# Mamba block, expert-gated rotary attention and feed-forward layer over eight sequences

A Trainium2 kernel in Tile, and a series of changes to it. Each change is traced through the code, then its result is given.

For each of eight sequences, `mamba(b)` runs a convolution, a selective scan and the expert gates. The `Pair` objects then run attention two heads at a time, and `feed_forward(b)` finishes the layer. The two generators are interleaved with the pair loop by `_Order`, a heap of due times against a model clock that `pe(us)` advances; that heap fixes the code order of the instructions on PE, DVE, Activation and Pool. Large activations share the tag `big` (4 KiB per slot), smaller ones `half`, and matmul results go through three two-bank `mm` tiles and one `sum` tile in PSUM. Residual rows, gates and scan inputs that are needed later or broadcast go through the DRAM tiles `x1_d`, `go_d` and `bc_d`, and Tile's dependencies order every reader behind the writer that precedes it in the code.

## The inputs

The reference program's inputs, by name, type and shape:

~~~text
L0_attn_x: float32 [8, 512, 256]
L0_attn_in_proj_w: float32 [1024, 256]
L0_attn_conv_w: float32 [512, 1, 4]
L0_attn_conv_b: float32 [512]
L0_attn_x_proj_w: float32 [33, 512]
L0_attn_dt_proj_w: float32 [512, 1]
L0_attn_dt_proj_b: float32 [512]
L0_attn_A_log: float32 [512, 16]
L0_attn_D: float32 [512]
L0_attn_out_proj_w: float32 [256, 512]
L0_ffn_Wq: float32 [16, 256, 64]
L0_ffn_Wk: float32 [16, 256, 64]
L0_ffn_Wv: float32 [16, 8, 256, 64]
L0_ffn_Wo: float32 [16, 8, 64, 256]
L0_ffn_Wsel_v: float32 [16, 8, 256]
L0_ffn_Wsel_o: float32 [16, 8, 256]
L0_ffn_ln1_g: float32 [256]
L0_ffn_ln1_b: float32 [256]
L0_ffn_ln2_g: float32 [256]
L0_ffn_ln2_b: float32 [256]
L0_ffn_W1: float32 [256, 1024]
L0_ffn_b1: float32 [1024]
L0_ffn_W2: float32 [1024, 256]
L0_ffn_b2: float32 [256]
~~~

## The kernel

This version passes the check below.

~~~python
import heapq
from contextlib import ExitStack
import concourse.bass as bass
import concourse.tile as tile
from concourse import mybir
from concourse._compat import with_exitstack
from concourse.masks import make_identity
F32 = mybir.dt.float32
AF = mybir.ActivationFunctionType
ALU = mybir.AluOpType
AX = mybir.AxisListType
PSUM = bass.MemoryType.PSUM
P = 128
B, S, D = 8, 512, 256
ND = D // P
NT = S // P
DI, NS, KC = 512, 16, 4
NC = DI // P
NG = 2
H, HP, E, F = 16, 64, 8, 1024
NF = F // P
NROT, BASE = 32, 10000.0
EPS = 1e-5
X0 = 6.5
S0 = 0.99849881774
FAR = 1e30
STEP = 9.6
MANUAL = {mybir.EngineType.PE, mybir.EngineType.DVE, mybir.EngineType.Activation, mybir.EngineType.Pool}
CW, CB, DTB, DD, AL = 0, 4, 5, 6, 7
NCH = AL + NS
class _Norm:
    def __init__(self, nc, const, pool):
        self.nc, self.pool = nc, pool
        self.power = const.tile([P, NT], F32, name="minus_half")
        nc.gpsimd.memset(self.power, -0.5)
    def __call__(self, out, rows):
        nc, n = self.nc, len(rows)
        st = self.pool.tile([P, n, 6], F32, tag="ln_st", name="ln_st")
        mv = self.pool.tile([P, n, 2], F32, tag="ln_mv", name="ln_mv")
        rs = self.pool.tile([P, n], F32, tag="ln_rs", name="ln_rs")
        for i, r in enumerate(rows):
            nc.vector.bn_stats(st[:, i, :], r)
            nc.vector.bn_aggr(mv[:, i, :], st[:, i, :])
            yield 0.7
        nc.vector.tensor_scalar(rs, mv[:, :, 1], EPS, None, ALU.add)
        nc.gpsimd.tensor_tensor(rs, rs, self.power[:, :n], ALU.pow)
        yield 2.2
        for i, r in enumerate(rows):
            nc.vector.tensor_scalar(
                out[:, i, :], r, mv[:, i, 0:1], rs[:, i : i + 1], ALU.subtract, ALU.mult
            )
            yield 0.7
class _Order:
    def __init__(self):
        self.now, self.n, self.queue = 0.0, 0, []
    def pe(self, us):
        self.now += us
    def after(self, us, do):
        heapq.heappush(self.queue, (self.now + us, self.n, do))
        self.n += 1
    def start(self, parts, us=0.0):
        def go():
            wait = next(parts, None)
            if wait is not None:
                self.after(wait, go)
        self.after(us, go)
    def run(self, until=None):
        while self.queue and (self.queue[0][0] <= self.now if until is None else not until()):
            at, _, do = heapq.heappop(self.queue)
            self.now = max(self.now, at)
            do()
@with_exitstack
def kernel_body(
    ctx: ExitStack,
    tc: tile.TileContext,
    x: bass.AP,
    m_in: bass.AP,
    m_chan: bass.AP,
    m_x: bass.AP,
    m_dt: bass.AP,
    m_out: bass.AP,
    wqk: bass.AP,
    wv: bass.AP,
    wo: bass.AP,
    wsel: bass.AP,
    w1: bass.AP,
    b1: bass.AP,
    w2: bass.AP,
    rows: bass.AP,
    rope: bass.AP,
    turn: bass.AP,
    out: bass.AP,
):
    nc = tc.nc
    const = ctx.enter_context(tc.tile_pool(name="const", bufs=1))
    small = ctx.enter_context(tc.tile_pool(name="small", bufs=4))
    ident = const.tile([P, P], F32, name="ident")
    make_identity(nc, ident)
    norm = _Norm(nc, const, small)
    args = (x, m_in, m_chan, m_x, m_dt, m_out, wqk, wv, wo, wsel, w1, b1, w2, rows, rope, turn)
    _layers(tc, ident, norm, *args, out)
def _layers(
    tc, ident, norm, x, m_in, m_chan, m_x, m_dt, m_out, wqk, wv, wo, wsel, w1, b1, w2, rows, rope,
    turn, out,
):
    nc = tc.nc
    with ExitStack() as ctx:
        pool = lambda name, bufs, **kw: ctx.enter_context(tc.tile_pool(name=name, bufs=bufs, **kw))
        const = pool("const1", 1)
        wpool = pool("weights", 2)
        seq = pool("seq", 2)
        big = pool("big", 6)
        half = pool("half", 5)
        work = pool("work", 2)
        one = pool("one", 1)
        step = pool("step", 2)
        small = pool("small1", 4)
        psum = pool("psum", 3, space=PSUM)
        psum_a = pool("psum_a", 1, space=PSUM)
        x1_d = [tc.dram_tile([P, NT, D], F32, name=f"x1_d_{b}") for b in range(B)]
        go_d = [tc.dram_tile([H * E, S], F32, name=f"go_d_{b}") for b in range(B)]
        bc_d = [tc.dram_tile([2 * NS + 1, S], F32, name=f"bc_d_{b}") for b in range(B)]
        wqk_d = [tc.dram_tile([P, 2, ND, P], F32, name=f"wqk_d_{i}") for i in range(H // 2)]
        chan = const.tile([P, NC, NCH], F32, name="chan")
        nc.sync.dma_start(out=chan, in_=m_chan)
        w_x = const.tile([P, NC, 2 * NS + 1], F32, name="w_x")
        nc.sync.dma_start(out=w_x, in_=m_x)
        w_dt = const.tile([P, NC], F32, name="w_dt")
        nc.sync.dma_start(out=w_dt, in_=m_dt.rearrange("o (m p) -> p (o m)", p=P))
        decay = const.tile([P, NC, NS], F32, name="decay")
        nc.scalar.activation(decay, chan[:, :, AL : AL + NS], AF.Exp)
        nc.vector.tensor_scalar(decay, decay, -1.0, None, ALU.mult)
        w_sel = const.tile([P, ND, 2 * H * E], F32, name="w_sel")
        nc.sync.dma_start(out=w_sel, in_=wsel)
        angle = const.tile([P, 2, 1, S], F32, name="angle")
        nc.sync.dma_start(out=angle[:, :, 0, :], in_=rope)
        half_turn = const.tile([P, P], F32, name="half_turn")
        nc.sync.dma_start(out=half_turn, in_=turn)
        b1_t = const.tile([P, NF], F32, name="b1_t")
        nc.sync.dma_start(out=b1_t, in_=b1)
        rows_t = const.tile([P, 5, D], F32, name="rows_t")
        nc.sync.dma_start(
            out=rows_t.rearrange("p r d -> p (r d)"), in_=rows.to_broadcast([P, 5 * D])
        )
        g1, o1, g2, o2, b2_t = (rows_t[:, i : i + 1, :].to_broadcast([P, NT, D]) for i in range(5))
        order = const.tile([P, E], F32, name="order")
        for e in range(E):
            nc.gpsimd.memset(order[:, e : e + 1], float(E - e))
        def scale_queries():
            for i in range(H // 2):
                w = wpool.tile([P, 2, ND, P], F32, tag="wqk", name=f"wqk_s_{i}")
                nc.sync.dma_start(out=w, in_=wqk[i])
                nc.vector.tensor_scalar(w[:, 0], w[:, 0], HP**-0.5, None, ALU.mult)
                nc.sync.dma_start(out=wqk_d[i], in_=w)
        def banks(name):
            return psum.tile([P, 2, S], F32, tag="mm", name=name)
        def to_features(to, frm, name):
            ps = banks(f"ps_tr_{name}")
            for c in range(ND):
                for t in range(NT):
                    nc.tensor.transpose(ps[:, c, bass.ts(t, P)], frm[:, t, bass.ts(c, P)], ident)
            nc.scalar.copy(to, ps)
        das = [const.tile([P, NG, S], F32, name=f"da_{i}") for i in range(2)]
        for da in das:
            nc.gpsimd.memset(da[:, :, 0:1], 0.0)
        n = NT * 2 * H
        state = {}
        order_of = _Order()
        pe, after = order_of.pe, order_of.after
        def mamba(b):
            xin = big.tile([P, NT, D], F32, tag="big", name=f"xin_{b}")
            nc.sync.dma_start(out=xin, in_=x[b].rearrange("(t p) d -> p t d", p=P))
            xn = big.tile([P, NT, D], F32, tag="big", name=f"xn_m_{b}")
            yield 0.1
            yield from norm(xn, [xin[:, t, :] for t in range(NT)])
            xt = one.tile([P, ND, S], F32, tag="xt_m", name=f"xt_m_{b}")
            to_features(xt, xn, f"m_{b}")
            pe(1.05)
            yield 1.5
            def project(m):
                w = wpool.tile([P, ND, 2 * P], F32, tag="w_m", name=f"w_in_{b}_{m}")
                nc.sync.dma_start(out=w, in_=m_in[:, :, m * P : (m + 2) * P])
                ps = banks(f"ps_in_{b}_{m}")
                for i in range(2):
                    for c in range(ND):
                        nc.tensor.matmul(
                            ps[:, i, :], lhsT=w[:, c, bass.ts(i, P)], rhs=xt[:, c, :],
                            start=(c == 0), stop=(c == ND - 1),
                        )
                pe(3.42)
                return ps
            xc = one.tile([P, NC, S], F32, tag="xc", name=f"xc_{b}")
            raw = []
            for m in range(0, NC, 2):
                ps = project(m)
                raw.append(big.tile([P, 2, S], F32, tag="big", name=f"raw_{b}_{m}"))
                nc.scalar.copy(raw[-1], ps)
                yield 1.5
            for m in range(NC):
                src, to = raw[m // 2][:, m % 2, :], xc[:, m, :]
                tap = lambda k: chan[:, m, CW + k : CW + k + 1]
                nc.vector.tensor_scalar(
                    to, src, tap(KC - 1), chan[:, m, CB : CB + 1], ALU.mult, ALU.add
                )
                for k in range(KC - 1):
                    yield 0.8
                    late = KC - 1 - k
                    nc.vector.scalar_tensor_tensor(
                        to[:, late:], src[:, : S - late], tap(k), to[:, late:], ALU.mult, ALU.add
                    )
                yield 0.8
            nc.scalar.activation(xc, xc, AF.Silu)
            yield 4.0
            px = banks(f"ps_x_{b}")
            for m in range(NC):
                nc.tensor.matmul(
                    px[: 2 * NS + 1, 0, :], lhsT=w_x[:, m, :], rhs=xc[:, m, :],
                    start=(m == 0), stop=(m == NC - 1),
                )
            pe(3.42)
            bcd = half.tile([2 * NS + 1, S], F32, tag="half", name=f"bcd_{b}")
            nc.scalar.copy(bcd, px[: 2 * NS + 1, 0, :])
            nc.sync.dma_start(out=bc_d[b], in_=bcd)
            row = half.tile([P, S], F32, tag="half", name=f"row_{b}")
            nc.sync.dma_start(
                out=row, in_=bc_d[b][2 * NS : 2 * NS + 1, :].to_broadcast([P, S])
            )
            yield 8.0
            dt = one.tile([P, NC, S], F32, tag="dt", name=f"dt_{b}")
            dtx = one.tile([P, NC, S], F32, tag="dtx", name=f"dtx_{b}")
            us, lns = [], []
            for m in range(0, NC, 2):
                u = big.tile([P, 2, S], F32, tag="big", name=f"u_{b}_{m}")
                for i in range(2):
                    v = dict(scale=w_dt[:, m + i : m + i + 1], bias=chan[:, m + i, DTB : DTB + 1])
                    nc.scalar.activation(u[:, i, :], row, AF.Abs, **v)
                    nc.scalar.activation(dt[:, m + i, :], row, AF.Relu, **v)
                    yield 1.4
                nc.scalar.activation(u, u, AF.Exp, scale=-1.0)
                us.append(u)
                yield 1.1
            for m in range(0, NC, 2):
                lns.append(big.tile([P, 2, S], F32, tag="big", name=f"ln_{b}_{m}"))
                nc.scalar.activation(lns[-1], us[m // 2], AF.Ln, bias=1.0)
            yield 2.5
            for m in range(0, NC, 2):
                two, u, ln = slice(m, m + 2), us[m // 2], lns[m // 2]
                w = big.tile([P, 2, S], F32, tag="big", name=f"w_{b}_{m}")
                nc.vector.tensor_scalar(w, u, 1.0, 1.0, ALU.add, ALU.subtract)
                yield 1.2
                nc.vector.tensor_tensor(u, u, w, ALU.subtract)
                yield 1.2
                nc.vector.tensor_tensor(ln, ln, u, ALU.add)
                yield 1.2
                nc.vector.tensor_tensor(dt[:, two], dt[:, two], ln, ALU.add)
                yield 1.2
                nc.vector.tensor_tensor(dtx[:, two], dt[:, two], xc[:, two], ALU.mult)
                yield 1.2
                for i in range(2):
                    nc.scalar.mul(xc[:, m + i, :], xc[:, m + i, :], chan[:, m + i, DD : DD + 1])
            def decays(k):
                g, m = k // NC * NG, k % NC
                for j in range(NG):
                    nc.scalar.activation(
                        das[k % 2][:, j, 1:S], dt[:, m, 1:S], AF.Exp,
                        scale=decay[:, m, g + j : g + j + 1],
                    )
            def add(k, h, j):
                nc.gpsimd.dma_start(out=xc[:, k % NC, :], in_=h[:, j, :], accum_op=ALU.add)
            scanning.add(b)
            steps = NS // NG * NC
            decays(0)
            hs = {}
            for k in range(steps):
                g, m = k // NC * NG, k % NC
                if m == 0:
                    bt = step.tile([P, NG, S], F32, tag="bt", name=f"bt_{b}_{g}")
                    ct = step.tile([P, NG, S], F32, tag="ct", name=f"ct_{b}_{g}")
                    for to, r in ((bt, g), (ct, NS + g)):
                        nc.sync.dma_start(
                            out=to.rearrange("p n s -> p (n s)"),
                            in_=bc_d[b][r : r + NG, :].rearrange("n s -> (n s)").unsqueeze(0)
                            .to_broadcast([P, NG * S]),
                        )
                h = hs[k] = step.tile([P, NG, S], F32, tag="h", bufs=4, name=f"h_{b}_{k}")
                nc.vector.tensor_tensor(
                    h, bt, dtx[:, m : m + 1, :].to_broadcast([P, NG, S]), ALU.mult
                )
                if k:
                    add(k - 1, hs[k - 1], 0)
                if k > 1:
                    add(k - 2, hs.pop(k - 2), 1)
                yield STEP * 0.3
                flat = h.rearrange("p n s -> p (n s)")
                nc.vector.tensor_tensor_scan(
                    flat, das[k % 2].rearrange("p n s -> p (n s)"), flat, 0.0, ALU.mult, ALU.add
                )
                if k + 1 < steps:
                    decays(k + 1)
                yield STEP * 0.4
                nc.vector.tensor_tensor(h, h, ct, ALU.mult)
                yield STEP * 0.3
            add(steps - 1, hs[steps - 1], 0)
            add(steps - 2, hs[steps - 2], 1)
            add(steps - 1, hs[steps - 1], 1)
            sz = []
            for m in range(0, NC, 2):
                ps = project(NC + m)
                sz.append(big.tile([P, 2, S], F32, tag="big", name=f"sz_{b}_{m}"))
                nc.scalar.activation(sz[-1], ps, AF.Silu)
                yield 1.5
            xin = big.tile([P, NT, D], F32, tag="big", name=f"xin_1_{b}")
            nc.sync.dma_start(out=xin, in_=x[b].rearrange("(t p) d -> p t d", p=P))
            yield 3.0
            for m in range(0, NC, 2):
                nc.vector.tensor_tensor(xc[:, m : m + 2], xc[:, m : m + 2], sz[m // 2], ALU.mult)
                yield 1.3
            w = []
            for m in range(0, NC, 2):
                w.append(wpool.tile([P, 2, D], F32, tag="w_m", name=f"w_out_{b}_{m}"))
                nc.sync.dma_start(out=w[-1], in_=m_out[:, m : m + 2, :])
            po = banks(f"ps_out_{b}").rearrange("p a (t d) -> p (a t) d", d=D)
            for t in range(NT):
                for m in range(NC):
                    nc.tensor.matmul(
                        po[:, t, :], lhsT=xc[:, m, bass.ts(t, P)], rhs=w[m // 2][:, m % 2, :],
                        start=(m == 0), stop=(m == NC - 1),
                    )
                pe(1.71)
                if t == 1:
                    yield 0.0
            x1 = big.tile([P, NT, D], F32, tag="big", name=f"x1_{b}")
            nc.scalar.copy(x1, po)
            yield 1.2
            yield from norm(x1, [x1[:, t, :] for t in range(NT)])
            nc.vector.tensor_tensor(x1, x1, xin, ALU.add)
            nc.sync.dma_start(out=x1_d[b], in_=x1)
            yield 1.3
            xn = big.tile([P, NT, D], F32, tag="big", name=f"xn_{b}")
            yield from norm(xn, [x1[:, t, :] for t in range(NT)])
            yield 0.5
            xt = seq.tile([P, ND, S], F32, tag="xt", name=f"xt_{b}")
            to_features(xt, xn, f"g_{b}")
            pe(1.05)
            yield 2.0
            key = big.tile([P, n, E], F32, tag="big", name=f"key_{b}")
            s = big.tile([P, n, E], F32, tag="big", name=f"s_{b}")
            ps = banks(f"ps_sel_{b}")
            for t in range(NT):
                for c in range(ND):
                    nc.tensor.matmul(
                        ps[:, t // 2, bass.ts(t % 2, 2 * H * E)], lhsT=xt[:, c, bass.ts(t, P)],
                        rhs=w_sel[:, c, :], start=(c == 0), stop=(c == ND - 1),
                    )
            pe(3.42)
            flat = ps.rearrange("p a (n e) -> p (a n) e", e=E)
            nc.vector.tensor_scalar(key, flat, X0, None, ALU.min)
            nc.scalar.activation(s, flat, AF.Exp, scale=-1.0)
            yield 1.5
            nc.vector.tensor_scalar(s, s, 1.0, None, ALU.add)
            yield 1.2
            gv = seq.tile([P, NT, H, E], F32, tag="gv", name=f"gv_{b}")
            gt = half.tile([P, NT, H, E], F32, tag="half", name=f"gt_{b}")
            which = "p (t g h) e -> p t g h e"
            for g, to in ((0, gv), (1, gt)):
                mine = lambda tile: tile.rearrange(which, t=NT, g=2)[:, :, g]
                sg, kg = mine(s), mine(key)
                nc.vector.reciprocal(sg, sg)
                yield 3.3
                a = half.tile([P, NT, H, E], F32, tag="half", name=f"a_{b}_{g}")
                nc.vector.tensor_scalar(a, sg, S0, 0.0, ALU.subtract, ALU.max)
                yield 0.7
                nc.vector.scalar_tensor_tensor(kg, a, 16.0, kg, ALU.mult, ALU.add)
                yield 0.7
                for k in range(2):
                    hit = half.tile([P, NT, H, E], F32, tag="half", name=f"hit_{b}_{g}_{k}")
                    top = small.tile([P, NT, H], F32, tag="top", bufs=1, name=f"top_{b}_{g}_{k}")
                    wide = top.unsqueeze(3).to_broadcast([P, NT, H, E])
                    nc.vector.tensor_reduce(top, kg, AX.X, ALU.max)
                    yield 0.7
                    nc.vector.tensor_tensor(hit, kg, wide, ALU.is_equal)
                    yield 0.7
                    nc.vector.tensor_tensor(
                        hit, hit, order.unsqueeze(1).unsqueeze(1).to_broadcast([P, NT, H, E]),
                        ALU.mult,
                    )
                    yield 0.7
                    nc.vector.tensor_reduce(top, hit, AX.X, ALU.max)
                    yield 0.7
                    nc.vector.tensor_tensor(hit, hit, wide, ALU.is_equal)
                    yield 0.7
                    if k == 0:
                        nc.vector.scalar_tensor_tensor(kg, hit, -FAR, kg, ALU.mult, ALU.add)
                        yield 0.7
                        nc.vector.tensor_tensor(to, sg, hit, ALU.mult)
                    else:
                        nc.vector.tensor_tensor(hit, sg, hit, ALU.mult)
                        yield 0.7
                        nc.vector.tensor_tensor(to, to, hit, ALU.add)
                    yield 0.7
                if g == 0:
                    state[b] = xt, gv
            yield 1.0
            ps = banks(f"ps_go_{b}")
            for t in range(NT):
                nc.tensor.transpose(
                    ps[:, 0, bass.ts(t, P)], gt[:, t].rearrange("p h e -> p (h e)"), ident
                )
            pe(0.6)
            go = half.tile([P, S], F32, tag="half", name=f"go_{b}")
            nc.scalar.copy(go, ps[:, 0, :])
            nc.sync.dma_start(out=go_d[b], in_=go)
            gated.add(b)
        class Pair:
            def __init__(self, b, pair):
                self.b, self.pair, self.id = b, pair, f"{b}_{pair}"
                self.xt, self.gv = state[b]
                self.p, self.og = {}, {}
            def project(self):
                w = wpool.tile([P, 2, ND, P], F32, tag="wqk", name=f"wqk_{self.id}")
                nc.sync.dma_start(out=w, in_=wqk_d[self.pair])
                ps = banks(f"ps_qk_{self.id}")
                for i in range(2):
                    for c in range(ND):
                        nc.tensor.matmul(
                            ps[:, i, :], lhsT=w[:, i, c, :], rhs=self.xt[:, c, :],
                            start=(c == 0), stop=(c == ND - 1),
                        )
                pe(3.42)
                self.sin = work.tile([P, 2, S], F32, tag="p", name=f"sin_{self.id}")
                nc.vector.tensor_tensor(
                    self.sin, ps, angle[:, 1].to_broadcast([P, 2, S]), ALU.mult
                )
                self.qk = one.tile([P, 2, S], F32, tag="qk", name=f"qk_{self.id}")
                nc.vector.tensor_tensor(
                    self.qk, ps, angle[:, 0].to_broadcast([P, 2, S]), ALU.mult
                )
            def rotate(self):
                pr = banks(f"ps_turn_{self.id}")
                for i in range(2):
                    nc.tensor.matmul(
                        pr[:, i, :], lhsT=half_turn, rhs=self.sin[:, i, :], start=True, stop=True
                    )
                pe(1.71)
                nc.vector.tensor_tensor(self.qk, self.qk, pr, ALU.add)
            def scores(self, t):
                if t == 0:
                    self.pt = one.tile([P, 2, NT, S], F32, tag="pt", name=f"pt_{self.id}")
                ps = banks(f"ps_s_{self.id}_{t}")
                for j in range(2):
                    feats = slice(j * HP, j * HP + HP)
                    nc.tensor.matmul(
                        ps[:, j, :], lhsT=self.qk[feats, 0, bass.ts(t, P)], rhs=self.qk[feats, 1, :],
                        start=True, stop=True,
                    )
                pe(1.13)
                low = small.tile([P, 2], F32, tag="low", name=f"low_{self.id}_{t}")
                nc.vector.tensor_reduce(low, ps, AX.X, ALU.max, negate=True)
                p = self.p[t] = work.tile([P, 2, S], F32, tag="p", name=f"p_{self.id}_{t}")
                total = small.tile([P, 2], F32, tag="total", name=f"total_{self.id}_{t}")
                def exponentials():
                    for j in range(2):
                        nc.scalar.activation(
                            p[:, j, :], ps[:, j, :], AF.Exp, bias=low[:, j : j + 1],
                            accum_out=total[:, j : j + 1],
                        )
                def scaled():
                    nc.vector.reciprocal(total, total)
                    for j in range(2):
                        nc.scalar.mul(p[:, j, :], p[:, j, :], total[:, j : j + 1])
                after(1.3, exponentials)
                after(3.4, scaled)
            def turn_over(self, t):
                pp = banks(f"ps_pt_{self.id}_{t}")
                for j in range(2):
                    for i in range(NT):
                        nc.tensor.transpose(
                            pp[:, j, bass.ts(i, P)], self.p[t][:, j, bass.ts(i, P)], ident
                        )
                pe(1.05)
                nc.scalar.copy(
                    self.pt[:, :, :, bass.ts(t, P)], pp.rearrange("p j (i q) -> p j i q", q=P)
                )
            def values(self, k):
                if k == 0:
                    self.v = one.tile([P, 2, NT, HP], F32, tag="v", name=f"v_{self.id}")
                j, t = k // 2, k % 2 * 2
                if t == 0:
                    self.wv = wpool.tile([P, ND, E * HP], F32, tag="wv", name=f"wv_{self.id}_{j}")
                    nc.sync.dma_start(out=self.wv, in_=wv[2 * self.pair + j])
                ps = banks(f"ps_v_{self.id}_{k}")
                for i in range(2):
                    for c in range(ND):
                        nc.tensor.matmul(
                            ps[:, i, :], lhsT=self.xt[:, c, bass.ts(t + i, P)],
                            rhs=self.wv[:, c, :], start=(c == 0), stop=(c == ND - 1),
                        )
                pe(3.42)
                ve = work.tile([P, 2, E, HP], F32, tag="ve", name=f"ve_{self.id}_{k}")
                gate = self.gv[:, t : t + 2, 2 * self.pair + j, :]
                nc.vector.tensor_tensor(
                    ve, ps.rearrange("p a (e i) -> p a e i", i=HP),
                    gate.unsqueeze(3).to_broadcast([P, 2, E, HP]), ALU.mult,
                )
                nc.gpsimd.tensor_tensor(ve[:, :, 0:4], ve[:, :, 0:4], ve[:, :, 4:8], ALU.add)
                nc.gpsimd.tensor_tensor(ve[:, :, 0:2], ve[:, :, 0:2], ve[:, :, 2:4], ALU.add)
                nc.gpsimd.tensor_tensor(
                    self.v[:, j, t : t + 2, :], ve[:, :, 0], ve[:, :, 1], ALU.add
                )
            def attend(self):
                po = banks(f"ps_o_{self.id}")
                for t in range(NT):
                    for j in range(2):
                        nc.tensor.matmul(
                            po[j * HP : j * HP + HP, 0, :], lhsT=self.v[:, j, t, :],
                            rhs=self.pt[:, j, t, :], start=(t == 0), stop=(t == NT - 1),
                        )
                pe(4.4)
                self.o = one.tile([P, 1, S], F32, tag="o", name=f"o_{self.id}")
                nc.scalar.copy(self.o, po[:, 0:1, :])
                after(0.8, lambda: self.weigh(0))
                after(2.0, lambda: self.weigh(1))
            def weigh(self, q):
                gb = wpool.tile([P, 2, S], F32, tag="gb", name=f"gb_{self.id}_{q}")
                for j in range(2):
                    r = (2 * self.pair + j) * E + 2 * q
                    nc.sync.dma_start(
                        out=gb[j * HP : j * HP + HP].rearrange("p e s -> p (e s)"),
                        in_=go_d[self.b][r : r + 2, :].rearrange("e s -> (e s)")
                        .unsqueeze(0).to_broadcast([HP, 2 * S]),
                    )
                og = self.og[q] = work.tile([P, 2, S], F32, tag="og", name=f"og_{self.id}_{q}")
                nc.vector.tensor_tensor(og, self.o.to_broadcast([P, 2, S]), gb, ALU.mult)
            def add_output(self, k):
                if self.pair == 0 and k == 0:
                    sums[self.b] = psum_a.tile([P, ND, S], F32, tag="sum", name=f"ps_a_{self.b}")
                pa, q, i = sums[self.b], k // 2, k % 2
                if i == 0:
                    w = self.wo = wpool.tile(
                        [P, 2, D], F32, tag="wo", bufs=3, name=f"wo_{self.id}_{q}"
                    )
                    for j in range(2):
                        nc.sync.dma_start(
                            out=w[j * HP : j * HP + HP],
                            in_=wo[2 * self.pair + j][:, q, :].rearrange("(i p) d -> p i d", i=2),
                        )
                for c in range(ND):
                    nc.tensor.matmul(
                        pa[:, c, :], lhsT=self.wo[:, i, bass.ts(c, P)], rhs=self.og[q][:, i, :],
                        start=(self.pair == 0 and k == 0),
                        stop=(self.pair == H // 2 - 1 and k == E - 1),
                    )
                pe(1.71)
                if i == 1 and q + 2 < E // 2:
                    self.weigh(q + 2)
        def feed_forward(b, pa):
            xt, _ = state.pop(b)
            acc = big.tile([P, ND, S], F32, tag="big", name=f"acc_{b}")
            nc.vector.tensor_tensor(acc, xt, pa, ALU.add)
            yield 2.0
            while b + 2 < B and b + 2 not in scanning:
                yield 2.0
            ps = banks(f"ps_acc_{b}")
            ps = ps.rearrange("p a (t d) -> p (a t) d", d=D)
            for t in range(NT):
                for c in range(ND):
                    nc.tensor.transpose(ps[:, t, bass.ts(c, P)], acc[:, c, bass.ts(t, P)], ident)
            pe(1.05)
            y = big.tile([P, NT, D], F32, tag="big", name=f"y_{b}")
            nc.scalar.copy(y, ps)
            yield 2.0
            slow = 2.0
            for wait in norm(y, [y[:, t, :] for t in range(NT)]):
                yield wait * slow
            nc.vector.tensor_tensor(y, y, g1, ALU.mult)
            yield 1.3 * slow
            nc.vector.tensor_tensor(y, y, o1, ALU.add)
            yield 1.3 * slow
            yt = big.tile([P, ND, S], F32, tag="big", name=f"yt_{b}")
            to_features(yt, y, f"f_{b}")
            pe(1.05)
            yield 2.0
            nc.vector.tensor_tensor(y, y, b2_t, ALU.add)
            for k in range(2):
                w = big.tile([P, ND, F // 2], F32, tag="big", name=f"w1_{b}_{k}")
                nc.sync.dma_start(out=w, in_=w1[:, :, k * F // 2 : (k + 1) * F // 2])
                hid = []
                for f in range(0, NF // 2, 2):
                    ps = banks(f"ps_f1_{b}_{k}_{f}")
                    h = big.tile([P, 2, S], F32, tag="big", name=f"hid_{b}_{k}_{f}")
                    for i in range(2):
                        at = k * NF // 2 + f + i
                        for c in range(ND):
                            nc.tensor.matmul(
                                ps[:, i, :], lhsT=w[:, c, bass.ts(f + i, P)], rhs=yt[:, c, :],
                                start=(c == 0), stop=(c == ND - 1),
                            )
                        pe(1.71)
                        nc.scalar.activation(
                            h[:, i, :], ps[:, i, :], AF.Relu, bias=b1_t[:, at : at + 1]
                        )
                    hid.append(h)
                    yield 6.0
                w = big.tile([P, NF // 2, D], F32, tag="big", name=f"w2_{b}_{k}")
                nc.sync.dma_start(out=w, in_=w2[:, k * NF // 2 : (k + 1) * NF // 2, :])
                ps = banks(f"ps_f2_{b}_{k}").rearrange("p a (t d) -> p (a t) d", d=D)
                for t in range(NT):
                    for f in range(NF // 2):
                        nc.tensor.matmul(
                            ps[:, t, :], lhsT=hid[f // 2][:, f % 2, bass.ts(t, P)], rhs=w[:, f, :],
                            start=(f == 0), stop=(f == NF // 2 - 1),
                        )
                    pe(1.71)
                    if t == 1:
                        yield 0.0
                nc.vector.tensor_tensor(y, y, ps, ALU.add)
                yield 6.0
            z = big.tile([P, NT, D], F32, tag="big", name=f"z_{b}")
            x1 = big.tile([P, NT, D], F32, tag="big", name=f"x1_f_{b}")
            nc.sync.dma_start(out=x1, in_=x1_d[b])
            for wait in norm(z, [y[:, t, :] for t in range(NT)]):
                yield wait * slow
            nc.vector.tensor_tensor(z, z, g2, ALU.mult)
            yield 1.3 * slow
            nc.vector.tensor_tensor(z, z, o2, ALU.add)
            yield 1.3 * slow
            for wait in norm(z, [z[:, t, :] for t in range(NT)]):
                yield wait * slow
            nc.vector.tensor_tensor(z, z, x1, ALU.add)
            nc.sync.dma_start(out=out[b].rearrange("(t p) d -> p t d", p=P), in_=z)
        sums, gated, scanning = {}, set(), set()
        def ahead(n):
            for part in (
                n.project, "v0", n.rotate, 0, 1, "s0", "v1", "s1", 2, 3, "t0", "s2", "v2", "t1",
                "s3", 4, 5, "v3", "t2", 6, "t3", 7,
            ):
                if isinstance(part, int):
                    if last:
                        last.add_output(part)
                elif isinstance(part, str):
                    {"v": n.values, "s": n.scores, "t": n.turn_over}[part[0]](int(part[1]))
                else:
                    part()
                order_of.run()
        last = None
        with tc.manual_schedule(engines=MANUAL):
            order_of.start(mamba(0))
            order_of.run(lambda: 0 in gated)
            scale_queries()
            for b in range(B):
                if b + 1 < B:
                    order_of.start(mamba(b + 1))
                for pair in range(H // 2):
                    now = Pair(b, pair)
                    ahead(now)
                    if pair == 0 and b:
                        order_of.start(feed_forward(b - 1, sums[b - 1]))
                    now.attend()
                    order_of.run()
                    last = now
                if b + 1 < B:
                    order_of.run(lambda: b + 1 in state)
            order_of.run(lambda: 1 in last.og)
            for k in range(E):
                last.add_output(k)
                order_of.run()
            order_of.start(feed_forward(B - 1, sums[B - 1]))
            order_of.run(lambda: not order_of.queue)
def _constants(np):
    half = NROT // 2
    inv = np.float32(BASE) ** (-np.arange(half, dtype=np.float32) / np.float32(half))
    ang = inv[:, None] * np.arange(S, dtype=np.float32)[None, :]
    cos, sin = np.ones((HP, S), np.float32), np.zeros((HP, S), np.float32)
    cos[:NROT] = np.tile(np.cos(ang), (2, 1))
    sin[:NROT] = np.tile(np.sin(ang), (2, 1))
    rope = np.stack([np.tile(cos, (2, 1)), np.tile(sin, (2, 1))], 1)
    turn = np.zeros((P, P), np.float32)
    for h in range(2):
        for i in range(half):
            a, b = h * HP + i, h * HP + half + i
            turn[b, a] = -1.0
            turn[a, b] = 1.0
    return rope, turn
def _laid_out(np, v):
    v = {k: np.asarray(a) for k, a in v.items()}
    m = {k[len("L0_attn_"):]: a for k, a in v.items() if k.startswith("L0_attn_")}
    f = {k[len("L0_ffn_"):]: a for k, a in v.items() if k.startswith("L0_ffn_")}
    def blocks(a):
        return np.moveaxis(a.reshape(-1, P, *a.shape[1:]), 0, 1)
    chan = np.concatenate(
        [m["conv_w"][:, 0, :]] + [m[k][:, None] for k in ("conv_b", "dt_proj_b", "D")] + [m["A_log"]], 1
    )
    x_rows = np.concatenate([m["x_proj_w"][1:], m["x_proj_w"][:1]], 0)
    qk = np.stack([f["Wq"], f["Wk"]], 0).reshape(2, H // 2, 2, ND, P, HP)
    qk = qk.transpose(1, 4, 0, 3, 2, 5).reshape(H // 2, P, 2, ND, P)
    wv = f["Wv"].reshape(H, E, ND, P, HP).transpose(0, 3, 2, 1, 4).reshape(H, P, ND, E * HP)
    wo = f["Wo"].reshape(H, E // 2, P, D).transpose(0, 2, 1, 3)
    sel = np.stack([f["Wsel_v"], f["Wsel_o"]], 0).reshape(2 * H * E, D)
    rope, turn = _constants(np)
    return {
        "x": m["x"],
        "m_in": blocks(m["in_proj_w"].T),
        "m_chan": blocks(chan),
        "m_x": blocks(x_rows.T),
        "m_dt": m["dt_proj_w"].reshape(1, DI),
        "m_out": blocks(m["out_proj_w"].T),
        "wqk": qk,
        "wv": wv,
        "wo": wo,
        "wsel": blocks(sel.T),
        "w1": blocks(f["W1"]),
        "b1": blocks(f["b1"]),
        "w2": blocks(f["W2"]),
        "rows": np.concatenate([f[k] for k in ("ln1_g", "ln1_b", "ln2_g", "ln2_b", "b2")])[None],
        "rope": rope,
        "turn": turn,
    }
def kernel(**inputs):
    import numpy as np
    import concourse.bacc as bacc
    from concourse.bass_utils import run_bass_kernel_spmd
    nc = bacc.Bacc("TRN2", target_bir_lowering=False, num_devices=1)
    arrays, args = {}, []
    for name, a in _laid_out(np, inputs).items():
        a = np.ascontiguousarray(a)
        arrays[f"in_{name}_dram"] = a
        dt = mybir.dt.from_np(a.dtype)
        args.append(nc.dram_tensor(f"in_{name}_dram", a.shape, dt, kind="ExternalInput").ap())
    args.append(nc.dram_tensor("out_dram", (B, S, D), F32, kind="ExternalOutput").ap())
    with tile.TileContext(nc) as tc:
        kernel_body(tc, *args)
    r = run_bass_kernel_spmd(nc, [arrays], core_ids=[0])
    return r.results[0]["out_dram"]
~~~

## The check

Each version is built for the chip and then run in the instruction-level simulator with its race detector on. The run must end, and the outputs must be finite and agree with the reference within bounds. A version can fail by a data race (a PSUM bank conflict among them), a semaphore race, a deadlock, NaN or inf, wrong values, a read of memory that it has not written, or a refusal by the build. The simulator fills memory that was never written with NaN and refuses most reads of bytes that still belong to an earlier tile. Tile gives a tile its slot at its first write; tiles of one tag take their slots in the order in which the code first writes them, while other ready work may be reordered; a deadlock over slots is found when the kernel is built.

## Change 1, to the kernel above

~~~diff
--- before.py
+++ after.py
@@ -93,7 +93,7 @@
 ):
     nc = tc.nc
     const = ctx.enter_context(tc.tile_pool(name="const", bufs=1))
-    small = ctx.enter_context(tc.tile_pool(name="small", bufs=4))
+    small = ctx.enter_context(tc.tile_pool(name="small", bufs=3))
     ident = const.tile([P, P], F32, name="ident")
     make_identity(nc, ident)
     norm = _Norm(nc, const, small)
@@ -109,7 +109,7 @@
         const = pool("const1", 1)
         wpool = pool("weights", 2)
         seq = pool("seq", 2)
-        big = pool("big", 6)
+        big = pool("big", 7)
         half = pool("half", 5)
         work = pool("work", 2)
         one = pool("one", 1)
~~~

The change reduces the `small` pool that `_Norm` draws from to three slots per tag and raises the `big` pool from six slots to seven. Two things are to be checked: whether three slots each of `ln_st`, `ln_mv` and `ln_rs` cover the norms that are interleaved, and whether all pools together, with the added `big` slot, fit in a partition of SBUF.

Norms are stepped by `mamba(b + 1)` and `feed_forward(b - 1)`, each through one `norm` at a time. What `mamba(b)` still does after `state[b] = xt, gv` contains no norm. At most two each of `ln_st`, `ln_mv` and `ln_rs` are live, so three slots cover them.

Per partition, `const` takes 0.53 KiB, `small` 3 x 160 B = 0.47, and `const1` 20.75, of which `das` is 8, `rows_t` 5 and `angle` 4. Then come `weights` 30, `seq` 12, `big` 7 x 4 = 28, `half` 10, `work` 24 and `one` 52. That is 177.75 KiB. The next pool is `step`: `bt` and `ct` with 2 x 4 each and `h` with 4 x 4, together 32 KiB.

The Trainium skill's page "SBUF — State Buffer" leaves about 208 KiB of a partition once the DMA-descriptor scratch is taken from 224. After 177.75 there remain 30.25, less than 32. The dropped `small` slot returns 160 B while the added `big` slot costs 4096, so `step` cannot be placed.

Verdict: the build refuses it.

Result: the version was refused by the build.

~~~text
ValueError: Not enough space for pool "step" with 32 kb per partition, max_allocated=0 in MemoryType.SB. There was 30.09375 kb per partition left
  Pool allocated at kernel.py:108
  line 731, in kernel: kernel_body(tc, *args)
~~~

## Change 2, to the kernel above

This one passes the check and is taken as given; a later change starts from it.

~~~diff
--- before.py
+++ after.py
@@ -55,15 +55,20 @@
         self.now, self.n, self.queue = 0.0, 0, []
     def pe(self, us):
         self.now += us
+    def at(self, time, do):
+        heapq.heappush(self.queue, (time, self.n, do))
+        self.n += 1
     def after(self, us, do):
-        heapq.heappush(self.queue, (self.now + us, self.n, do))
-        self.n += 1
+        self.at(self.now + us, do)
     def start(self, parts, us=0.0):
+        due = [self.now + us]
         def go():
+            begin = self.now
             wait = next(parts, None)
             if wait is not None:
-                self.after(wait, go)
-        self.after(us, go)
+                due[0] += wait + self.now - begin
+                self.at(due[0], go)
+        self.at(due[0], go)
     def run(self, until=None):
         while self.queue and (self.queue[0][0] <= self.now if until is None else not until()):
             at, _, do = heapq.heappop(self.queue)
@@ -93,7 +98,7 @@
 ):
     nc = tc.nc
     const = ctx.enter_context(tc.tile_pool(name="const", bufs=1))
-    small = ctx.enter_context(tc.tile_pool(name="small", bufs=4))
+    small = ctx.enter_context(tc.tile_pool(name="small", bufs=3))
     ident = const.tile([P, P], F32, name="ident")
     make_identity(nc, ident)
     norm = _Norm(nc, const, small)
~~~

## Change 3, on top of change 2

This one passes the check and is taken as given; some later changes start from it.

~~~diff
--- before.py
+++ after.py
@@ -24,7 +24,7 @@
 X0 = 6.5
 S0 = 0.99849881774
 FAR = 1e30
-STEP = 9.6
+STEP, ALONE = 9.6, 4.8
 MANUAL = {mybir.EngineType.PE, mybir.EngineType.DVE, mybir.EngineType.Activation, mybir.EngineType.Pool}
 CW, CB, DTB, DD, AL = 0, 4, 5, 6, 7
 NCH = AL + NS
@@ -114,7 +114,7 @@
         const = pool("const1", 1)
         wpool = pool("weights", 2)
         seq = pool("seq", 2)
-        big = pool("big", 6)
+        big = pool("big", 7)
         half = pool("half", 5)
         work = pool("work", 2)
         one = pool("one", 1)
@@ -143,11 +143,11 @@
         nc.sync.dma_start(out=half_turn, in_=turn)
         b1_t = const.tile([P, NF], F32, name="b1_t")
         nc.sync.dma_start(out=b1_t, in_=b1)
-        rows_t = const.tile([P, 5, D], F32, name="rows_t")
+        rows_t = const.tile([P, 4, D], F32, name="rows_t")
         nc.sync.dma_start(
-            out=rows_t.rearrange("p r d -> p (r d)"), in_=rows.to_broadcast([P, 5 * D])
+            out=rows_t.rearrange("p r d -> p (r d)"), in_=rows[:, : 4 * D].to_broadcast([P, 4 * D])
         )
-        g1, o1, g2, o2, b2_t = (rows_t[:, i : i + 1, :].to_broadcast([P, NT, D]) for i in range(5))
+        g1, o1, g2, o2 = (rows_t[:, i : i + 1, :].to_broadcast([P, NT, D]) for i in range(4))
         order = const.tile([P, E], F32, name="order")
         for e in range(E):
             nc.gpsimd.memset(order[:, e : e + 1], float(E - e))
@@ -176,6 +176,7 @@
             xin = big.tile([P, NT, D], F32, tag="big", name=f"xin_{b}")
             nc.sync.dma_start(out=xin, in_=x[b].rearrange("(t p) d -> p t d", p=P))
             xn = big.tile([P, NT, D], F32, tag="big", name=f"xn_m_{b}")
+            step_us = STEP if b else ALONE
             yield 0.1
             yield from norm(xn, [xin[:, t, :] for t in range(NT)])
             xt = one.tile([P, ND, S], F32, tag="xt_m", name=f"xt_m_{b}")
@@ -250,11 +251,12 @@
             yield 2.5
             for m in range(0, NC, 2):
                 two, u, ln = slice(m, m + 2), us[m // 2], lns[m // 2]
-                w = big.tile([P, 2, S], F32, tag="big", name=f"w_{b}_{m}")
-                nc.vector.tensor_scalar(w, u, 1.0, 1.0, ALU.add, ALU.subtract)
-                yield 1.2
-                nc.vector.tensor_tensor(u, u, w, ALU.subtract)
-                yield 1.2
+                for i in range(2):
+                    w = half.tile([P, S], F32, tag="half", name=f"w_{b}_{m + i}")
+                    nc.vector.tensor_scalar(w, u[:, i, :], 1.0, 1.0, ALU.add, ALU.subtract)
+                    yield 0.6
+                    nc.vector.tensor_tensor(u[:, i, :], u[:, i, :], w, ALU.subtract)
+                    yield 0.7
                 nc.vector.tensor_tensor(ln, ln, u, ALU.add)
                 yield 1.2
                 nc.vector.tensor_tensor(dt[:, two], dt[:, two], ln, ALU.add)
@@ -295,19 +297,21 @@
                     add(k - 1, hs[k - 1], 0)
                 if k > 1:
                     add(k - 2, hs.pop(k - 2), 1)
-                yield STEP * 0.3
+                yield step_us * 0.3
                 flat = h.rearrange("p n s -> p (n s)")
                 nc.vector.tensor_tensor_scan(
                     flat, das[k % 2].rearrange("p n s -> p (n s)"), flat, 0.0, ALU.mult, ALU.add
                 )
                 if k + 1 < steps:
                     decays(k + 1)
-                yield STEP * 0.4
+                yield step_us * 0.4
                 nc.vector.tensor_tensor(h, h, ct, ALU.mult)
-                yield STEP * 0.3
+                yield step_us * 0.3
             add(steps - 1, hs[steps - 1], 0)
             add(steps - 2, hs[steps - 2], 1)
             add(steps - 1, hs[steps - 1], 1)
+            while b >= 2 and b - 2 not in finished:
+                yield 2.0
             sz = []
             for m in range(0, NC, 2):
                 ps = project(NC + m)
@@ -334,6 +338,8 @@
                 pe(1.71)
                 if t == 1:
                     yield 0.0
+            if b + 1 < B:
+                order_of.start(mamba(b + 1), 1.0)
             x1 = big.tile([P, NT, D], F32, tag="big", name=f"x1_{b}")
             nc.scalar.copy(x1, po)
             yield 1.2
@@ -542,7 +548,7 @@
                 pa, q, i = sums[self.b], k // 2, k % 2
                 if i == 0:
                     w = self.wo = wpool.tile(
-                        [P, 2, D], F32, tag="wo", bufs=3, name=f"wo_{self.id}_{q}"
+                        [P, 2, D], F32, tag="wo", name=f"wo_{self.id}_{q}"
                     )
                     for j in range(2):
                         nc.sync.dma_start(
@@ -585,7 +591,9 @@
             to_features(yt, y, f"f_{b}")
             pe(1.05)
             yield 2.0
-            nc.vector.tensor_tensor(y, y, b2_t, ALU.add)
+            b2 = half.tile([P, 1, D], F32, tag="half", name=f"b2_{b}")
+            nc.sync.dma_start(out=b2[:, 0, :], in_=rows[:, 4 * D :].to_broadcast([P, D]))
+            nc.vector.tensor_tensor(y, y, b2.to_broadcast([P, NT, D]), ALU.add)
             for k in range(2):
                 w = big.tile([P, ND, F // 2], F32, tag="big", name=f"w1_{b}_{k}")
                 nc.sync.dma_start(out=w, in_=w1[:, :, k * F // 2 : (k + 1) * F // 2])
@@ -633,7 +641,8 @@
                 yield wait * slow
             nc.vector.tensor_tensor(z, z, x1, ALU.add)
             nc.sync.dma_start(out=out[b].rearrange("(t p) d -> p t d", p=P), in_=z)
-        sums, gated, scanning = {}, set(), set()
+            finished.add(b)
+        sums, gated, scanning, finished = {}, set(), set(), set()
         def ahead(n):
             for part in (
                 n.project, "v0", n.rotate, 0, 1, "s0", "v1", "s1", 2, 3, "t0", "s2", "v2", "t1",
@@ -650,16 +659,15 @@
         last = None
         with tc.manual_schedule(engines=MANUAL):
             order_of.start(mamba(0))
-            order_of.run(lambda: 0 in gated)
+            order_of.run(lambda: 0 in state)
             scale_queries()
             for b in range(B):
-                if b + 1 < B:
-                    order_of.start(mamba(b + 1))
                 for pair in range(H // 2):
                     now = Pair(b, pair)
                     ahead(now)
                     if pair == 0 and b:
                         order_of.start(feed_forward(b - 1, sums[b - 1]))
+                    order_of.run(lambda: b in gated)
                     now.attend()
                     order_of.run()
                     last = now
~~~

## Change 4, on top of change 3

~~~diff
--- before.py
+++ after.py
@@ -24,7 +24,7 @@
 X0 = 6.5
 S0 = 0.99849881774
 FAR = 1e30
-STEP, ALONE = 9.6, 4.8
+STEP, ALONE = 10.2, 4.8
 MANUAL = {mybir.EngineType.PE, mybir.EngineType.DVE, mybir.EngineType.Activation, mybir.EngineType.Pool}
 CW, CB, DTB, DD, AL = 0, 4, 5, 6, 7
 NCH = AL + NS
@@ -55,20 +55,15 @@
         self.now, self.n, self.queue = 0.0, 0, []
     def pe(self, us):
         self.now += us
-    def at(self, time, do):
-        heapq.heappush(self.queue, (time, self.n, do))
+    def after(self, us, do):
+        heapq.heappush(self.queue, (self.now + us, self.n, do))
         self.n += 1
-    def after(self, us, do):
-        self.at(self.now + us, do)
     def start(self, parts, us=0.0):
-        due = [self.now + us]
         def go():
-            begin = self.now
             wait = next(parts, None)
             if wait is not None:
-                due[0] += wait + self.now - begin
-                self.at(due[0], go)
-        self.at(due[0], go)
+                self.after(wait, go)
+        self.after(us, go)
     def run(self, until=None):
         while self.queue and (self.queue[0][0] <= self.now if until is None else not until()):
             at, _, do = heapq.heappop(self.queue)
@@ -98,7 +93,7 @@
 ):
     nc = tc.nc
     const = ctx.enter_context(tc.tile_pool(name="const", bufs=1))
-    small = ctx.enter_context(tc.tile_pool(name="small", bufs=3))
+    small = ctx.enter_context(tc.tile_pool(name="small", bufs=4))
     ident = const.tile([P, P], F32, name="ident")
     make_identity(nc, ident)
     norm = _Norm(nc, const, small)
@@ -143,11 +138,11 @@
         nc.sync.dma_start(out=half_turn, in_=turn)
         b1_t = const.tile([P, NF], F32, name="b1_t")
         nc.sync.dma_start(out=b1_t, in_=b1)
-        rows_t = const.tile([P, 4, D], F32, name="rows_t")
+        rows_t = const.tile([P, 5, D], F32, name="rows_t")
         nc.sync.dma_start(
-            out=rows_t.rearrange("p r d -> p (r d)"), in_=rows[:, : 4 * D].to_broadcast([P, 4 * D])
+            out=rows_t.rearrange("p r d -> p (r d)"), in_=rows.to_broadcast([P, 5 * D])
         )
-        g1, o1, g2, o2 = (rows_t[:, i : i + 1, :].to_broadcast([P, NT, D]) for i in range(4))
+        g1, o1, g2, o2, b2_t = (rows_t[:, i : i + 1, :].to_broadcast([P, NT, D]) for i in range(5))
         order = const.tile([P, E], F32, name="order")
         for e in range(E):
             nc.gpsimd.memset(order[:, e : e + 1], float(E - e))
@@ -591,9 +586,7 @@
             to_features(yt, y, f"f_{b}")
             pe(1.05)
             yield 2.0
-            b2 = half.tile([P, 1, D], F32, tag="half", name=f"b2_{b}")
-            nc.sync.dma_start(out=b2[:, 0, :], in_=rows[:, 4 * D :].to_broadcast([P, D]))
-            nc.vector.tensor_tensor(y, y, b2.to_broadcast([P, NT, D]), ALU.add)
+            nc.vector.tensor_tensor(y, y, b2_t, ALU.add)
             for k in range(2):
                 w = big.tile([P, ND, F // 2], F32, tag="big", name=f"w1_{b}_{k}")
                 nc.sync.dma_start(out=w, in_=w1[:, :, k * F // 2 : (k + 1) * F // 2])
@@ -667,7 +660,6 @@
                     ahead(now)
                     if pair == 0 and b:
                         order_of.start(feed_forward(b - 1, sums[b - 1]))
-                    order_of.run(lambda: b in gated)
                     now.attend()
                     order_of.run()
                     last = now
~~~

The change restores the simpler `_Order`, the fourth `small` slot and the resident `b2_t`, sets `STEP` to 10.2, and drops the run until `b in gated` before `attend`. Two things are to be checked: whether the write of `go_d[b]` still precedes every `weigh` that reads it, and whether the larger `rows_t` and `small` fit in SBUF beside seven `big` slots.

From `state[b] = xt, gv`, `mamba(b)` needs 18 resumptions to reach the DMA into `go_d[b]`. With `self.after(wait, go)` counted from `self.now`, one `order_of.run()` resumes a generator here at most once. For `b` = 0 and pair 0, `last` is None, so 14 parts of `ahead` advance the clock, and the run after `attend` makes 15. In the next pair, `project` adds 3.42 µs; its run gives resumption 16 and also pops both `weigh` calls, due at 0.8 and 2.0. They read `go_d[0]` ahead of its write, which is a fault.

That fault needs the kernel to run; pools are laid out at the build. `const` 0.53, `small` 4 x 160 B = 0.63, `const1` 20.75 with five rows, `weights` 28, `seq` 12, `big` 28, `half` 10, `work` 24 and `one` 52 make 175.91 KiB.

`step` adds 32 and `small1` 0.5: 208.41, against the about 208 KiB that the Trainium skill's page "SBUF — State Buffer" leaves. So the last two pools, `step` and `small1`, do not both fit, and the build stops there first.

Verdict: the build refuses it.

Result: the version was refused by the build.

~~~text
ValueError: Not enough space for pool "step" with 32 kb per partition, max_allocated=0 in MemoryType.SB. There was 31.9375 kb per partition left
  Pool allocated at kernel.py:108
  line 736, in kernel: kernel_body(tc, *args)
~~~

## Change 5, on top of change 3

~~~diff
--- before.py
+++ after.py
@@ -24,7 +24,7 @@
 X0 = 6.5
 S0 = 0.99849881774
 FAR = 1e30
-STEP, ALONE = 9.6, 4.8
+STEP, ALONE = 10.2, 4.8
 MANUAL = {mybir.EngineType.PE, mybir.EngineType.DVE, mybir.EngineType.Activation, mybir.EngineType.Pool}
 CW, CB, DTB, DD, AL = 0, 4, 5, 6, 7
 NCH = AL + NS
@@ -55,20 +55,15 @@
         self.now, self.n, self.queue = 0.0, 0, []
     def pe(self, us):
         self.now += us
-    def at(self, time, do):
-        heapq.heappush(self.queue, (time, self.n, do))
+    def after(self, us, do):
+        heapq.heappush(self.queue, (self.now + us, self.n, do))
         self.n += 1
-    def after(self, us, do):
-        self.at(self.now + us, do)
     def start(self, parts, us=0.0):
-        due = [self.now + us]
         def go():
-            begin = self.now
             wait = next(parts, None)
             if wait is not None:
-                due[0] += wait + self.now - begin
-                self.at(due[0], go)
-        self.at(due[0], go)
+                self.after(wait, go)
+        self.after(us, go)
     def run(self, until=None):
         while self.queue and (self.queue[0][0] <= self.now if until is None else not until()):
             at, _, do = heapq.heappop(self.queue)
~~~

The change times each generator part from `self.now` again instead of from its own due time, and raises `STEP` to 10.2. Two things are to be checked: whether the resulting order of first writes lets every `big` and `half` tile obtain a slot without a circular wait, and whether three slots each of `ln_st`, `ln_mv` and `ln_rs` cover the norms that this order interleaves.

The timing moves parts, but three gates bound what is live. `mamba(b + 1)` starts only after the `ps_out` matmuls of `mamba(b)`, whose tail holds two `big` tiles. Up to its scan it holds at most four, two `u_` and two `ln_`. `feed_forward(b - 1)` holds `acc` alone until `b + 1` is in `scanning`, so the sum is seven. After that the scan holds none, and `feed_forward` five beside the tail's two. `b - 2 not in finished` holds back `sz` until that `feed_forward` has ended. The tail's 59 resumptions, most of them 0.7 µs apart, end before the 96 of the scan of `mamba(b + 1)`, each at least 3 µs apart, so `mamba(b + 2)` has not started. Seven slots suffice.

For `half`, the tail holds `gt` and `hit`, the head `bcd` and `row` or one `w_`, and `feed_forward` one `b2`, at most five. `order_of.run(lambda: b in gated)` still puts the `go_d[b]` write before `attend`.

Where there is a `mamba(b + 1)`, a norm of `feed_forward(b - 1)` begins only once `b + 1` is in `scanning`, when the first norm of `mamba(b + 1)` is over, and ends before its next one. With the tail of `mamba(b)` that is two sets of `ln_` tiles for three slots.

Verdict: it passes the check.

Result: the version passed the check.

## Change 6, on top of change 3

~~~diff
--- before.py
+++ after.py
@@ -55,20 +55,15 @@
         self.now, self.n, self.queue = 0.0, 0, []
     def pe(self, us):
         self.now += us
-    def at(self, time, do):
-        heapq.heappush(self.queue, (time, self.n, do))
+    def after(self, us, do):
+        heapq.heappush(self.queue, (self.now + us, self.n, do))
         self.n += 1
-    def after(self, us, do):
-        self.at(self.now + us, do)
     def start(self, parts, us=0.0):
-        due = [self.now + us]
         def go():
-            begin = self.now
             wait = next(parts, None)
             if wait is not None:
-                due[0] += wait + self.now - begin
-                self.at(due[0], go)
-        self.at(due[0], go)
+                self.after(wait, go)
+        self.after(us, go)
     def run(self, until=None):
         while self.queue and (self.queue[0][0] <= self.now if until is None else not until()):
             at, _, do = heapq.heappop(self.queue)
@@ -98,7 +93,7 @@
 ):
     nc = tc.nc
     const = ctx.enter_context(tc.tile_pool(name="const", bufs=1))
-    small = ctx.enter_context(tc.tile_pool(name="small", bufs=3))
+    small = ctx.enter_context(tc.tile_pool(name="small", bufs=4))
     ident = const.tile([P, P], F32, name="ident")
     make_identity(nc, ident)
     norm = _Norm(nc, const, small)
~~~

The change times each generator part from `self.now` again instead of from its own due time, and gives `_Norm` four slots per tag. Two things are to be checked: whether the fourth `small` slot still fits in SBUF beside seven `big` slots, and whether the resulting interleaving of `mamba` and `feed_forward` lets every `big` and `half` tile obtain its slot without a circular wait.

The fourth slot adds 96 + 32 + 32 = 160 B. Per partition the pools are then `const` 0.53 KiB, `small` 0.63, `const1` 19.75 with four rows, `weights` 28, `seq` 12, `big` 28, `half` 10, `work` 24, `one` 52, `step` 32 and `small1` 0.5. The sum is 207.41 KiB, under the about 208 KiB that a partition offers after the DMA-descriptor scratch.

The order of first writes changes, but the waits on sets bound the live tiles. Past its `ps_out` matmuls `mamba(b)` holds two `big` tiles and starts `mamba(b + 1)`, which holds at most two `u_` and two `ln_`. `feed_forward(b - 1)` adds `acc` and polls until `b + 1` is in `scanning`: 2 + 4 + 1 = 7. Afterwards it is 2 + 0 + 5 = 7, and `sz` waits for `finished`. The tail's 59 resumptions, most of them 0.7 µs apart, end before the 96 of that scan, each at least 2.88 µs apart, so `mamba(b + 2)` has not started.

In `half`, `gt` and `hit` from the tail, `bcd` and `row` from the head, and one `b2` make five for five slots. Each first write therefore finds its slot released by accesses earlier in the code, and no circle can form.

Verdict: it passes the check.

Result: the version passed the check.

## Change 7, on top of change 3

~~~diff
--- before.py
+++ after.py
@@ -114,7 +114,7 @@
         const = pool("const1", 1)
         wpool = pool("weights", 2)
         seq = pool("seq", 2)
-        big = pool("big", 7)
+        big = pool("big", 6)
         half = pool("half", 5)
         work = pool("work", 2)
         one = pool("one", 1)
@@ -143,11 +143,11 @@
         nc.sync.dma_start(out=half_turn, in_=turn)
         b1_t = const.tile([P, NF], F32, name="b1_t")
         nc.sync.dma_start(out=b1_t, in_=b1)
-        rows_t = const.tile([P, 4, D], F32, name="rows_t")
+        rows_t = const.tile([P, 5, D], F32, name="rows_t")
         nc.sync.dma_start(
-            out=rows_t.rearrange("p r d -> p (r d)"), in_=rows[:, : 4 * D].to_broadcast([P, 4 * D])
+            out=rows_t.rearrange("p r d -> p (r d)"), in_=rows.to_broadcast([P, 5 * D])
         )
-        g1, o1, g2, o2 = (rows_t[:, i : i + 1, :].to_broadcast([P, NT, D]) for i in range(4))
+        g1, o1, g2, o2, b2_t = (rows_t[:, i : i + 1, :].to_broadcast([P, NT, D]) for i in range(5))
         order = const.tile([P, E], F32, name="order")
         for e in range(E):
             nc.gpsimd.memset(order[:, e : e + 1], float(E - e))
~~~

The change lowers the `big` pool from seven slots to six and loads all five rows into `rows_t` again, naming `b2_t`. Two things are to be checked: whether `feed_forward` still adds the right bias through its own `b2` tile, and whether six `big` slots suffice when `mamba(b)`, `mamba(b + 1)` and `feed_forward` overlap.

`_laid_out` concatenates `ln1_g`, `ln1_b`, `ln2_g`, `ln2_b` and `b2`, so columns from `4 * D` are the last bias. `feed_forward` still loads `rows[:, 4 * D :]` into its own `b2` tile of `half` and adds `b2.to_broadcast([P, NT, D])`. `b2_t` is a view that no instruction reads, and `g1` to `o2` keep indices 0 to 3. `const1` grows by 1 KiB while `big` shrinks by 4.

For `big`, the tail of `mamba(b)` holds two tiles and `mamba(b + 1)` at most four before its scan, which is six. `acc` must not join them. The tail needs 3.3 + 16 x 0.7 + 1.0 = 15.5 µs of due time after `state[b]`. `feed_forward(b - 1)` starts after the `ahead` of pair 0, whose parts add 41.2 µs, and each `order_of.run()` pops every part that is due. So `key` and `s` are finished first.

Then `acc` beside four makes five. During the scan `feed_forward` alone holds five, and `sz` with `xin_1`, three tiles, waits on `finished`. Six slots suffice.

Verdict: it passes the check.

Result: the version passed the check.

## Change 8, on top of change 3

~~~diff
--- before.py
+++ after.py
@@ -139,8 +139,11 @@
         nc.sync.dma_start(out=w_sel, in_=wsel)
         angle = const.tile([P, 2, 1, S], F32, name="angle")
         nc.sync.dma_start(out=angle[:, :, 0, :], in_=rope)
-        half_turn = const.tile([P, P], F32, name="half_turn")
+        half_turn = half.tile([P, P], F32, tag="half", name="half_turn")
         nc.sync.dma_start(out=half_turn, in_=turn)
+        sign = const.tile([P, 1], F32, name="sign")
+        nc.vector.tensor_reduce(sign, half_turn, AX.X, ALU.add)
+        nc.vector.tensor_scalar(angle[:, 1, 0, :], angle[:, 1, 0, :], sign, None, ALU.mult)
         b1_t = const.tile([P, NF], F32, name="b1_t")
         nc.sync.dma_start(out=b1_t, in_=b1)
         rows_t = const.tile([P, 4, D], F32, name="rows_t")
@@ -548,7 +551,7 @@
                 pa, q, i = sums[self.b], k // 2, k % 2
                 if i == 0:
                     w = self.wo = wpool.tile(
-                        [P, 2, D], F32, tag="wo", name=f"wo_{self.id}_{q}"
+                        [P, 2, D], F32, tag="wo", bufs=3, name=f"wo_{self.id}_{q}"
                     )
                     for j in range(2):
                         nc.sync.dma_start(
@@ -643,10 +646,16 @@
             nc.sync.dma_start(out=out[b].rearrange("(t p) d -> p t d", p=P), in_=z)
             finished.add(b)
         sums, gated, scanning, finished = {}, set(), set(), set()
-        def ahead(n):
+        def follow(b, pair):
+            b, pair = (b, pair + 1) if pair + 1 < H // 2 else (b + 1, 0)
+            if b < B:
+                order_of.run(lambda: b in state)
+                pairs[b, pair] = Pair(b, pair)
+                pairs[b, pair].project()
+        def ahead(n, following):
             for part in (
-                n.project, "v0", n.rotate, 0, 1, "s0", "v1", "s1", 2, 3, "t0", "s2", "v2", "t1",
-                "s3", 4, 5, "v3", "t2", 6, "t3", 7,
+                "v0", 0, 1, "s0", "v1", "s1", 2, 3, "t0", "s2", "v2", "t1", "s3", 4, 5, "v3", "t2",
+                following, 6, "t3", 7,
             ):
                 if isinstance(part, int):
                     if last:
@@ -659,20 +668,21 @@
         last = None
         with tc.manual_schedule(engines=MANUAL):
             order_of.start(mamba(0))
+            order_of.run(lambda: 0 in scanning)
+            scale_queries()
             order_of.run(lambda: 0 in state)
-            scale_queries()
+            pairs = {}
+            follow(-1, H // 2 - 1)
             for b in range(B):
                 for pair in range(H // 2):
-                    now = Pair(b, pair)
-                    ahead(now)
+                    now = pairs.pop((b, pair))
+                    ahead(now, lambda: follow(b, pair))
                     if pair == 0 and b:
                         order_of.start(feed_forward(b - 1, sums[b - 1]))
                     order_of.run(lambda: b in gated)
                     now.attend()
                     order_of.run()
                     last = now
-                if b + 1 < B:
-                    order_of.run(lambda: b + 1 in state)
             order_of.run(lambda: 1 in last.og)
             for k in range(E):
                 last.add_output(k)
~~~

The change projects each pair one pair early through `follow`, folds the row sums of `half_turn` into `angle`, moves `half_turn` to `half`, and gives `wo` three slots. Two things are to be checked: whether `rotate` adds the turned term to every pair's `qk` before `scores` reads it, and whether the third `wo` slot fits in SBUF.

In the version it starts from, the tuple in `ahead` names `n.rotate` between `"v0"` and `"s0"`. The new tuple runs from `"v0"` through `following` to 7 without it. `follow` calls `project`, which ends with the `angle[:, 0]` product into `qk`. `scores` therefore reads `qk` with the cosine term alone, so the turned term is missing from every pair. This spoils values, which only a run can show.

Space is settled earlier, when the build lays out the pools. `const1` loses the 512 B of `half_turn` and gains 32 B for `sign`, giving 19.28 KiB; `half` stays at five slots, 10. The third `wo` slot costs 2, so `weights` is 30. With `const` 0.53, `small` 0.47, `seq` 12, `big` 28, `work` 24 and `one` 52, the pools ahead of `step` take 176.28.

`step` asks for 8 + 8 + 16 = 32, which makes 208.28 KiB. The Trainium skill's page "SBUF — State Buffer" leaves about 208, so `step` does not fit and the build ends before any value is computed.

Verdict: the build refuses it.

Result: the version was refused by the build.

~~~text
ValueError: Not enough space for pool "step" with 32 kb per partition, max_allocated=0 in MemoryType.SB. There was 31.5625 kb per partition left
  Pool allocated at kernel.py:113
  line 754, in kernel: kernel_body(tc, *args)
~~~

## Change 9, to the kernel above

~~~diff
--- before.py
+++ after.py
@@ -435,14 +435,15 @@
                 nc.vector.tensor_tensor(
                     self.qk, ps, angle[:, 0].to_broadcast([P, 2, S]), ALU.mult
                 )
+                after(2.6, self.rotate)
             def rotate(self):
-                pr = banks(f"ps_turn_{self.id}")
-                for i in range(2):
-                    nc.tensor.matmul(
-                        pr[:, i, :], lhsT=half_turn, rhs=self.sin[:, i, :], start=True, stop=True
-                    )
-                pe(1.71)
-                nc.vector.tensor_tensor(self.qk, self.qk, pr, ALU.add)
+                for j in range(0, P, HP):
+                    for to, frm in ((j, j + NROT // 2), (j + NROT // 2, j)):
+                        nc.gpsimd.dma_start(
+                            out=self.qk[to : to + NROT // 2].rearrange("p i s -> p (i s)"),
+                            in_=self.sin[frm : frm + NROT // 2].rearrange("p i s -> p (i s)"),
+                            accum_op=ALU.add,
+                        )
             def scores(self, t):
                 if t == 0:
                     self.pt = one.tile([P, 2, NT, S], F32, tag="pt", name=f"pt_{self.id}")
@@ -537,7 +538,7 @@
                 pa, q, i = sums[self.b], k // 2, k % 2
                 if i == 0:
                     w = self.wo = wpool.tile(
-                        [P, 2, D], F32, tag="wo", bufs=3, name=f"wo_{self.id}_{q}"
+                        [P, 2, D], F32, tag="wo", name=f"wo_{self.id}_{q}"
                     )
                     for j in range(2):
                         nc.sync.dma_start(
~~~

The change replaces the `half_turn` matmul in `rotate` with accumulating DMAs from `sin` into `qk`, schedules `rotate` from `project`, and gives `wo` two slots. Two things are to be checked: whether the terms added to `qk` carry the signs that `half_turn` gave them, and whether `rotate` runs exactly once per pair before `scores` reads `qk`.

With a = `h * HP + i` and b = a + 16, `_constants` sets `turn[b, a] = -1.0` and `turn[a, b] = 1.0`. The matmul with `lhsT=half_turn` therefore gave row a the value -sin[b] and row b the value +sin[a]. `sin` is the product with `angle[:, 1]`, loaded unsigned from `rope`. The new DMAs use `accum_op=ALU.add` in both directions, so row a receives +sin[b]: the sign is lost on 16 rows of each head.

`project` now ends with `after(2.6, self.rotate)`, yet the tuple in `ahead` still reads `n.project, "v0", n.rotate`. After `project`, `"v0"` advances the clock by 3.42 µs, so the following `order_of.run()` pops the scheduled `rotate`. The next entry, `n.rotate`, issues the same four DMAs again. Both runs come before `"s0"`.

By the time `scores` reads `qk`, row a has gained 2 sin[b] instead of -sin[b], and row b 2 sin[a] instead of sin[a]. Either fault alone changes the queries and keys of every pair, so the softmax weights and the output are wrong.

Verdict: it gives wrong values.

Result: the version gave wrong values.

~~~text
output 0 (8, 512, 256): relative error 6.954e-01 (under 2e-2 is asked for); farthest at (4, 6, 163): 5.357854843139648 for -5.582847595214844
~~~
